# Attention bias of the fast score phase: one wide bias matmul per group, and the widened constant it reads

A Trainium2 kernel in raw Bass, reviewed for correctness before it was run.

## The reference

~~~python
import numpy as np
import jax
import jax.numpy as jnp
def _softmax(x, axis=-1):
    return jax.nn.softmax(x, axis=axis)
def _gelu(x):
    return jax.nn.gelu(x, approximate=True)
def _silu(x):
    return jax.nn.silu(x)
def _sigmoid(x):
    return jax.nn.sigmoid(x)
def _layernorm(x, axis=-1, eps=1e-05):
    m = jnp.mean(x, axis=axis, keepdims=True)
    v = jnp.var(x, axis=axis, keepdims=True)
    return (x - m) / jnp.sqrt(v + eps)
def _scatter_add(tgt, idx, src, axis=0):
    return tgt.at[idx].add(src)
def _segment_sum(src, seg, n):
    return jax.ops.segment_sum(src, seg, n)
kernel_name = 'mk_gnn_resnorm_d4_gnn_r32_4737c1'
def setup_inputs(seed: int=0):
    np.random.seed(seed)
    _w = jnp.asarray
    def _rec_inputs():
        import jax
        import jax.numpy as jnp
        _gk = jax.random.key(seed)
        x = -0.0003713 + 1 * jax.random.normal(jax.random.fold_in(_gk, 1), (3125, 128), jnp.float32)
        _s = jax.random.randint(jax.random.fold_in(_gk, 2), (50000,), 0, 3125, jnp.int32)
        _d = jax.random.randint(jax.random.fold_in(_gk, 3), (50000,), 0, 3125, jnp.int32)
        _loop = jnp.arange(3125, dtype=jnp.int32)
        src = jnp.concatenate([_s, _d, _loop])
        dst = jnp.concatenate([_d, _s, _loop])
        _o = jnp.argsort(dst, stable=True)
        src = src[_o]
        dst = dst[_o]
        edge_attr_3 = 0.000844983 + 0.999762 * jax.random.normal(jax.random.fold_in(_gk, 11), (103125, 3), jnp.float32)
        edge_attr_64 = 0.000102155 + 1.00015 * jax.random.normal(jax.random.fold_in(_gk, 12), (103125, 64), jnp.float32)
        edge_weight = jax.random.uniform(jax.random.fold_in(_gk, 14), (103125,), jnp.float32, 0.0, 0.999999)
        edge_weight1 = jax.random.uniform(jax.random.fold_in(_gk, 15), (103125, 1), jnp.float32, 0.0, 5.99999)
        return (x, src, dst, edge_attr_3, edge_attr_64, edge_weight, edge_weight1)
    x, src, dst, edge_attr_3, edge_attr_64, edge_weight, edge_weight1 = _rec_inputs()
    def _L0_gnn_setup():
        import jax, jax.numpy as jnp
        import numpy as np
        N_NODES = 3125
        N_EDGES = 15625
        IN_CH = 128
        EDGE_CH = 64
        def _glorot(key, shape):
            fan_in, fan_out = (shape[0], shape[1])
            lim = (6.0 / (fan_in + fan_out)) ** 0.5
            return jax.random.uniform(key, shape, jnp.float32, -lim, lim)
        key = jax.random.key(seed)
        ks = jax.random.split(key, 14)
        x = jax.random.normal(ks[0], (N_NODES, IN_CH), jnp.float32)
        edge_index = jax.random.randint(ks[1], (2, N_EDGES), 0, N_NODES, jnp.int64)
        edge_attr = jax.random.normal(ks[2], (N_EDGES, EDGE_CH), jnp.float32)
        timestamps = jax.random.uniform(ks[3], (N_EDGES,), jnp.float32)
        We1 = _glorot(ks[4], (EDGE_CH, 2 * EDGE_CH))
        be1 = jnp.zeros((2 * EDGE_CH,), jnp.float32)
        We2 = _glorot(ks[5], (2 * EDGE_CH, IN_CH))
        be2 = jnp.zeros((IN_CH,), jnp.float32)
        Wt = _glorot(ks[6], (1, IN_CH))
        bt = jnp.zeros((IN_CH,), jnp.float32)
        Wn1 = _glorot(ks[7], (2 * IN_CH, IN_CH))
        bn1 = jnp.zeros((IN_CH,), jnp.float32)
        Wn2 = _glorot(ks[8], (IN_CH, IN_CH))
        bn2 = jnp.zeros((IN_CH,), jnp.float32)
        return {'x': x, 'edge_index': edge_index, 'edge_attr': edge_attr, 'timestamps': timestamps, 'We1': We1, 'be1': be1, 'We2': We2, 'be2': be2, 'Wt': Wt, 'bt': bt, 'Wn1': Wn1, 'bn1': bn1, 'Wn2': Wn2, 'bn2': bn2}
    _L0_gnn_all = _L0_gnn_setup()
    _L0_gnn_in = {k: v for k, v in _L0_gnn_all.items() if k in ('We1', 'be1', 'We2', 'be2', 'Wt', 'bt', 'Wn1', 'bn1', 'Wn2', 'bn2')}
    del _L0_gnn_all
    def _L1_gnn_setup():
        import jax, jax.numpy as jnp
        import numpy as np
        import math
        N = 1250
        E = 20000
        HID = 128
        H = 8
        HD = HID // H
        CUTOFF = 5.0
        LN_EPS = 1e-05
        def _linear_params(key, out_d, in_d):
            k1, k2 = jax.random.split(key)
            s = 1.0 / np.sqrt(in_d)
            W = jax.random.uniform(k1, (out_d, in_d), minval=-s, maxval=s, dtype=jnp.float32)
            b = jax.random.uniform(k2, (out_d,), minval=-s, maxval=s, dtype=jnp.float32)
            return (W, b)
        key = jax.random.key(seed)
        ks = jax.random.split(key, 12)
        x = jax.random.normal(ks[0], (N, HID), dtype=jnp.float32)
        edge_index = jax.random.randint(ks[1], (2, E), 0, N, dtype=jnp.int64)
        edge_vec = jax.random.normal(ks[2], (E, 3), dtype=jnp.float32)
        edge_length = jax.random.uniform(ks[3], (E, 1), dtype=jnp.float32) * 6.0
        Wq, bq = _linear_params(ks[4], HID, HID)
        Wk, bk = _linear_params(ks[5], HID, HID)
        Wv, bv = _linear_params(ks[6], HID, HID)
        We1, be1 = _linear_params(ks[7], HID, 1)
        We2, be2 = _linear_params(ks[8], H, HID)
        Wo, bo = _linear_params(ks[9], HID, HID)
        ln_g = jnp.ones((HID,), jnp.float32)
        ln_b = jnp.zeros((HID,), jnp.float32)
        return {'x': x, 'edge_vec': edge_vec, 'edge_length': edge_length, 'Wq': Wq, 'bq': bq, 'Wk': Wk, 'bk': bk, 'Wv': Wv, 'bv': bv, 'We1': We1, 'be1': be1, 'We2': We2, 'be2': be2, 'Wo': Wo, 'bo': bo, 'ln_g': ln_g, 'ln_b': ln_b, 'edge_index': edge_index}
    _L1_gnn_all = _L1_gnn_setup()
    _L1_gnn_in = {k: v for k, v in _L1_gnn_all.items() if k in ('Wq', 'bq', 'Wk', 'bk', 'Wv', 'bv', 'We1', 'be1', 'We2', 'be2', 'Wo', 'bo', 'ln_g', 'ln_b')}
    del _L1_gnn_all
    def _L2_gnn_setup():
        import jax, jax.numpy as jnp
        import numpy as np
        N = 50000
        E = 25000
        IN_DIM = 128
        OUT_DIM = 128
        key = jax.random.key(seed)
        k1, k2, k3, k4, k5, k6 = jax.random.split(key, 6)
        x = jax.random.normal(k1, (N, IN_DIM), dtype=jnp.float32)
        edge_index = jax.random.randint(k2, (2, E), 0, N, dtype=jnp.int64)
        bound = 1.0 / np.sqrt(IN_DIM)
        w_self = jax.random.uniform(k3, (OUT_DIM, IN_DIM), minval=-bound, maxval=bound, dtype=jnp.float32)
        b_self = jax.random.uniform(k4, (OUT_DIM,), minval=-bound, maxval=bound, dtype=jnp.float32)
        w_neigh = jax.random.uniform(k5, (OUT_DIM, IN_DIM), minval=-bound, maxval=bound, dtype=jnp.float32)
        b_neigh = jax.random.uniform(k6, (OUT_DIM,), minval=-bound, maxval=bound, dtype=jnp.float32)
        return {'x': x, 'edge_index': edge_index, 'w_self': w_self, 'b_self': b_self, 'w_neigh': w_neigh, 'b_neigh': b_neigh}
    _L2_gnn_all = _L2_gnn_setup()
    _L2_gnn_in = {k: v for k, v in _L2_gnn_all.items() if k in ('w_self', 'b_self', 'w_neigh', 'b_neigh')}
    del _L2_gnn_all
    def _L3_gnn_setup():
        import jax, jax.numpy as jnp
        import numpy as np
        N_NODES = 3125
        IN_CH = 128
        HID_CH = 128
        N_EDGES = 50000
        def gcn_conv(x, edge_index, W, b):
            n = x.shape[0]
            loops = jnp.arange(n, dtype=edge_index.dtype)
            row = jnp.concatenate([edge_index[0], loops])
            col = jnp.concatenate([edge_index[1], loops])
            deg = jax.ops.segment_sum(jnp.ones_like(col, dtype=x.dtype), col, num_segments=n)
            dinv = jnp.where(deg > 0, jax.lax.rsqrt(deg), 0.0)
            norm = dinv[row] * dinv[col]
            h = x @ W
            msg = h[row] * norm[:, None]
            out = jax.ops.segment_sum(msg, col, num_segments=n)
            return out + b
        def mish(x):
            return x * jnp.tanh(jax.nn.softplus(x))
        key = jax.random.key(seed)
        k1, k2, k3, k4 = jax.random.split(key, 4)
        x = jax.random.normal(k1, (N_NODES, IN_CH), dtype=jnp.float32)
        edge_index = jax.random.randint(k2, (2, N_EDGES), 0, N_NODES, dtype=jnp.int64)
        limit = float(np.sqrt(6.0 / (IN_CH + HID_CH)))
        W = jax.random.uniform(k3, (IN_CH, HID_CH), minval=-limit, maxval=limit, dtype=jnp.float32)
        b = jnp.zeros((HID_CH,), dtype=jnp.float32)
        return {'x': x, 'edge_index': edge_index, 'W': W, 'b': b}
    _L3_gnn_all = _L3_gnn_setup()
    _L3_gnn_in = {k: v for k, v in _L3_gnn_all.items() if k in ('W', 'b')}
    del _L3_gnn_all
    return {'x': x, 'src': src, 'dst': dst, 'edge_attr_3': edge_attr_3, 'edge_attr_64': edge_attr_64, 'edge_weight': edge_weight, 'edge_weight1': edge_weight1, 'L0_gnn_We1': _L0_gnn_in['We1'], 'L0_gnn_be1': _L0_gnn_in['be1'], 'L0_gnn_We2': _L0_gnn_in['We2'], 'L0_gnn_be2': _L0_gnn_in['be2'], 'L0_gnn_Wt': _L0_gnn_in['Wt'], 'L0_gnn_bt': _L0_gnn_in['bt'], 'L0_gnn_Wn1': _L0_gnn_in['Wn1'], 'L0_gnn_bn1': _L0_gnn_in['bn1'], 'L0_gnn_Wn2': _L0_gnn_in['Wn2'], 'L0_gnn_bn2': _L0_gnn_in['bn2'], 'L1_gnn_Wq': _L1_gnn_in['Wq'], 'L1_gnn_bq': _L1_gnn_in['bq'], 'L1_gnn_Wk': _L1_gnn_in['Wk'], 'L1_gnn_bk': _L1_gnn_in['bk'], 'L1_gnn_Wv': _L1_gnn_in['Wv'], 'L1_gnn_bv': _L1_gnn_in['bv'], 'L1_gnn_We1': _L1_gnn_in['We1'], 'L1_gnn_be1': _L1_gnn_in['be1'], 'L1_gnn_We2': _L1_gnn_in['We2'], 'L1_gnn_be2': _L1_gnn_in['be2'], 'L1_gnn_Wo': _L1_gnn_in['Wo'], 'L1_gnn_bo': _L1_gnn_in['bo'], 'L1_gnn_ln_g': _L1_gnn_in['ln_g'], 'L1_gnn_ln_b': _L1_gnn_in['ln_b'], 'L2_gnn_w_self': _L2_gnn_in['w_self'], 'L2_gnn_b_self': _L2_gnn_in['b_self'], 'L2_gnn_w_neigh': _L2_gnn_in['w_neigh'], 'L2_gnn_b_neigh': _L2_gnn_in['b_neigh'], 'L3_gnn_W': _L3_gnn_in['W'], 'L3_gnn_b': _L3_gnn_in['b']}
def reference(x, src, dst, edge_attr_3, edge_attr_64, edge_weight, edge_weight1, L0_gnn_We1, L0_gnn_be1, L0_gnn_We2, L0_gnn_be2, L0_gnn_Wt, L0_gnn_bt, L0_gnn_Wn1, L0_gnn_bn1, L0_gnn_Wn2, L0_gnn_bn2, L1_gnn_Wq, L1_gnn_bq, L1_gnn_Wk, L1_gnn_bk, L1_gnn_Wv, L1_gnn_bv, L1_gnn_We1, L1_gnn_be1, L1_gnn_We2, L1_gnn_be2, L1_gnn_Wo, L1_gnn_bo, L1_gnn_ln_g, L1_gnn_ln_b, L2_gnn_w_self, L2_gnn_b_self, L2_gnn_w_neigh, L2_gnn_b_neigh, L3_gnn_W, L3_gnn_b):
    import jax
    import jax.numpy as jnp
    def _L0_gnn_ref(x, edge_index, edge_attr, timestamps, We1, be1, We2, be2, Wt, bt, Wn1, bn1, Wn2, bn2):
        import jax, jax.numpy as jnp
        import numpy as np
        N_NODES = 3125
        N_EDGES = 15625
        IN_CH = 128
        EDGE_CH = 64
        def _glorot(key, shape):
            fan_in, fan_out = (shape[0], shape[1])
            lim = (6.0 / (fan_in + fan_out)) ** 0.5
            return jax.random.uniform(key, shape, jnp.float32, -lim, lim)
        ts = timestamps[:, None]
        ef = jax.nn.relu(edge_attr @ We1 + be1) @ We2 + be2
        tw = jax.nn.sigmoid(ts @ Wt + bt)
        ef = ef * tw
        row, col = (edge_index[0], edge_index[1])
        combined = jnp.concatenate([x[row], ef], axis=1)
        msg = jax.nn.relu(combined @ Wn1 + bn1) @ Wn2 + bn2
        out = jax.ops.segment_sum(msg, col, num_segments=x.shape[0])
        return out + x
    def _L1_gnn_ref(x, edge_vec, edge_length, Wq, bq, Wk, bk, Wv, bv, We1, be1, We2, be2, Wo, bo, ln_g, ln_b, edge_index):
        import jax, jax.numpy as jnp
        import numpy as np
        import math
        N = 1250
        E = 20000
        HID = 128
        H = 8
        HD = HID // H
        CUTOFF = 5.0
        LN_EPS = 1e-05
        def _linear_params(key, out_d, in_d):
            k1, k2 = jax.random.split(key)
            s = 1.0 / np.sqrt(in_d)
            W = jax.random.uniform(k1, (out_d, in_d), minval=-s, maxval=s, dtype=jnp.float32)
            b = jax.random.uniform(k2, (out_d,), minval=-s, maxval=s, dtype=jnp.float32)
            return (W, b)
        row, col = (edge_index[0], edge_index[1])
        n = x.shape[0]
        q = (x @ Wq.T + bq).reshape(n, H, HD)
        k = (x @ Wk.T + bk).reshape(n, H, HD)
        v = (x @ Wv.T + bv).reshape(n, H, HD)
        attn = jnp.einsum('ehd,ehd->eh', q[row], k[col]) / math.sqrt(HD)
        edge_bias = jax.nn.silu(edge_length @ We1.T + be1) @ We2.T + be2
        attn = attn + edge_bias
        cut = 0.5 * (jnp.cos(edge_length * math.pi / CUTOFF) + 1.0)
        cut = cut * (edge_length < CUTOFF).astype(jnp.float32)
        attn = attn * cut
        attn_exp = jnp.exp(attn - jnp.max(attn, axis=0, keepdims=True))
        attn_sum = jax.ops.segment_sum(attn_exp, row, num_segments=n)
        attn = attn_exp / (attn_sum[row] + 1e-08)
        out = jax.ops.segment_sum(attn[:, :, None] * v[col], row, num_segments=n)
        out = out.reshape(n, HID) @ Wo.T + bo
        h = x + out
        mu = jnp.mean(h, axis=-1, keepdims=True)
        var = jnp.mean(jnp.square(h - mu), axis=-1, keepdims=True)
        return (h - mu) / jnp.sqrt(var + LN_EPS) * ln_g + ln_b
    def _L2_gnn_ref(x, edge_index, w_self, b_self, w_neigh, b_neigh):
        import jax, jax.numpy as jnp
        import numpy as np
        N = 50000
        E = 25000
        IN_DIM = 128
        OUT_DIM = 128
        src = edge_index[0]
        dst = edge_index[1]
        n = x.shape[0]
        agg = jax.ops.segment_sum(x[src], dst, num_segments=n)
        deg = jax.ops.segment_sum(jnp.ones((src.shape[0],), dtype=x.dtype), dst, num_segments=n)
        deg = jnp.maximum(deg, 1.0)[:, None]
        mean_neigh = agg / deg
        return x @ w_self.T + b_self + mean_neigh @ w_neigh.T + b_neigh
    def _L3_gnn_ref(x, edge_index, W, b):
        import jax, jax.numpy as jnp
        import numpy as np
        N_NODES = 3125
        IN_CH = 128
        HID_CH = 128
        N_EDGES = 50000
        def gcn_conv(x, edge_index, W, b):
            n = x.shape[0]
            loops = jnp.arange(n, dtype=edge_index.dtype)
            row = jnp.concatenate([edge_index[0], loops])
            col = jnp.concatenate([edge_index[1], loops])
            deg = jax.ops.segment_sum(jnp.ones_like(col, dtype=x.dtype), col, num_segments=n)
            dinv = jnp.where(deg > 0, jax.lax.rsqrt(deg), 0.0)
            norm = dinv[row] * dinv[col]
            h = x @ W
            msg = h[row] * norm[:, None]
            out = jax.ops.segment_sum(msg, col, num_segments=n)
            return out + b
        def mish(x):
            return x * jnp.tanh(jax.nn.softplus(x))
        return mish(gcn_conv(x, edge_index, W, b))
    edge_index = jnp.stack([src, dst])
    x = _layernorm(x + _L0_gnn_ref(x, edge_index, edge_attr_64, edge_weight, L0_gnn_We1, L0_gnn_be1, L0_gnn_We2, L0_gnn_be2, L0_gnn_Wt, L0_gnn_bt, L0_gnn_Wn1, L0_gnn_bn1, L0_gnn_Wn2, L0_gnn_bn2), axis=-1)
    x = _layernorm(x + _L1_gnn_ref(x, edge_attr_3, edge_weight1, L1_gnn_Wq, L1_gnn_bq, L1_gnn_Wk, L1_gnn_bk, L1_gnn_Wv, L1_gnn_bv, L1_gnn_We1, L1_gnn_be1, L1_gnn_We2, L1_gnn_be2, L1_gnn_Wo, L1_gnn_bo, L1_gnn_ln_g, L1_gnn_ln_b, edge_index), axis=-1)
    x = _layernorm(x + _L2_gnn_ref(x, edge_index, L2_gnn_w_self, L2_gnn_b_self, L2_gnn_w_neigh, L2_gnn_b_neigh), axis=-1)
    x = _layernorm(x + _L3_gnn_ref(x, edge_index, L3_gnn_W, L3_gnn_b), axis=-1)
    return x
_drawn_inputs = setup_inputs
def setup_inputs(seed=0):
    import zlib
    import numpy as np
    out = dict(_drawn_inputs(seed))
    spreads = {'L0_gnn_be1': (0.0, 0.278),
     'L0_gnn_be2': (0.0, 0.1),
     'L0_gnn_bt': (0.0, 2.0),
     'L0_gnn_bn1': (0.0, 0.1),
     'L0_gnn_bn2': (0.0, 0.1),
     'L1_gnn_ln_g': (1.0, 0.2),
     'L1_gnn_ln_b': (0.0, 0.1),
     'L3_gnn_b': (0.0, 0.1)}
    factors = {'edge_weight': 106.552,
     'edge_weight1': 8.0,
     'L0_gnn_Wt': 8.0,
     'L1_gnn_Wq': 8.0,
     'L1_gnn_bq': 27.245,
     'L1_gnn_Wk': 8.0,
     'L1_gnn_bk': 64.0,
     'L1_gnn_bv': 4.601,
     'L1_gnn_We1': 8.0,
     'L1_gnn_be1': 8.0,
     'L1_gnn_We2': 8.0,
     'L1_gnn_be2': 179.797,
     'L1_gnn_bo': 2.735}
    for name, (base, spread) in spreads.items():
        noise = np.random.default_rng([zlib.crc32(name.encode()), seed]).standard_normal(out[name].shape)
        drawn = base * np.exp(spread * noise) if base else spread * noise
        out[name] = jnp.asarray(drawn.astype(out[name].dtype))
    for name, factor in factors.items():
        out[name] = (out[name] * factor).astype(out[name].dtype)
    return out
~~~

## The kernel before

This version passed the check below.

Parts that the change does not touch are left out, as marked.

~~~python
from contextlib import ExitStack
import numpy as np
import concourse.bass as bass
from concourse import mybir
F32 = mybir.dt.float32
BF16 = mybir.dt.bfloat16
F16 = mybir.dt.float16
I32 = mybir.dt.int32
ALU = mybir.AluOpType
ACT = mybir.ActivationFunctionType
AX = mybir.AxisListType.X
P = 125
K = 15
GK = 3
G = K // GK
C = 128
H = 8
W = C + H
TABLES = 5
R = 64
HALF = (13, 12)
FLAG_STEP = 9
LN_EPS = 1e-5
CUTOFF = 5.0
# ... lines 25 to 28 left out
class Gnn:
# ... lines 30 to 40 left out
    def sbuf(self, name, shape, dt):
        return self.nc.sbuf_tensor(self.unique(name), shape, dt)
    def psum(self, name, shape, dt):
        return self.nc.psum_tensor(self.unique(name), shape, dt)
    def sem(self, ctx, name):
        s = ctx.enter_context(self.nc.semaphore(name))
# ... lines 47 to 193 left out
def node_linear(g, name, src, outs):
    nc, NB = g.nc, g.NB
    B = 5
    assert NB % B == 0 and len(outs) <= 3
    with ExitStack() as ph:
# ... lines 199 to 215 left out
        def _(pe):
            pe.sem_inc(turned_ready, 1)
            with pe.Fori(0, NB // B) as i:
# ... lines 219 to 225 left out
                for o, (weight, _, _) in enumerate(outs):
                    for b in range(B):
                        ins = pe.matmul(out_ps[o][:, b, :], turned[:, b, :], weight[:], start=True, stop=True)
                ins.then_inc(product_ready, 1)
        @block.vector
# ... lines 231 to 296 left out
def collect_sums(g, total, scratch, tables):
    nc, NB, N = g.nc, g.NB, g.N
    with ExitStack() as ph:
# ... lines 300 to 302 left out
        B = len(scratch) if scratch else 1
# ... lines 304 to 318 left out
class Scatter:
# ... lines 320 to 351 left out
    def key_rows_and_sums(self, pe, s):
# ... lines 353 to 360 left out
        for i in range(G):
# ... lines 362 to 364 left out
            for k in range(GK):
                t = i * GK + k
                ins = pe.matmul(self.sum_ps[:, k * W:(k + 1) * W], self.same[:, t, :], self.msg[:, t, :],
                                start=True, stop=True)
            ins.then_inc(self.summed, 1)
    def sums_to_sbuf(self, act, s):
# ... lines 371 to 421 left out
def edges_l0(g):
# ... lines 423 to 426 left out
    D = ea_dram.shape[3]
    with ExitStack() as ph:
# ... lines 429 to 454 left out
        def _(pe):
# ... lines 456 to 458 left out
            with pe.Fori(0, S) as s:
                for i in range(G):
# ... lines 461 to 468 left out
                    pe.matmul(ts_ps[:, 0:GK * P], t["Wt_row"][:], ts_tiles[:, i * GK:(i + 1) * GK, :],
                              start=True, stop=True).then_inc(ts_spread, 1)
                for i in range(G):
                    pe.wait_ge(eaT_out, s * G + (i + 2))
                    pe.wait_ge(h1_out, s * G + (i + 1))
                    pe.matmul(h1_ps[:, 0:GK * P], t["L0_gnn_We1"][:],
                              eaT[:, i * GK:(i + 1) * GK, :].rearrange("c k p -> c (k p)"),
                              start=True, stop=True).then_inc(h1_ready, 1)
                for i in range(G):
                    pe.wait_ge(h1_out, s * G + (i + 2))
                    pe.wait_ge(ef_out, s * G + (i + 1))
                    pe.matmul(ef_ps[:, 0:GK * P], t["L0_gnn_We2"][:],
                              h1T[:, i * GK:(i + 1) * GK, :].rearrange("c k p -> c (k p)"),
                              start=True, stop=True).then_inc(ef_ready, 1)
                for i in range(G):
                    pe.wait_ge(ef_out, s * G + (i + 2))
                    pe.wait_ge(added, s * G + (i + 1))
                    for k in range(GK):
                        ins = pe.matmul(pre_ps[0:P, k * C:(k + 1) * C], efT[:, i * GK + k, :], t["Wn1_edge"][:],
                                        start=True, stop=True)
                    ins.then_inc(pre_ready, 1)
                sc.key_rows_and_sums(pe, s)
# ... lines 491 to 556 left out
def edges_l1_scores(g):
    nc, S, t = g.nc, g.S, g.t
    len_dram = g.ins["edge_weight1"].rearrange("(s n) o -> s (n o)", n=P * K)
    with ExitStack() as ph:
# ... lines 561 to 563 left out
        row = sb("len_row", [1, P * K])
        hidT = sb("hidT", [C, K, P])
        dots = sb("dots", [P, K, H])
        len_ps = ph.enter_context(g.psum("len_ps", [C, 512], F32))
        bias_ps = ph.enter_context(g.psum("bias_ps", [P, GK, H], F32))
        sem = lambda name: g.sem(ph, name)
        row_in, spread, hid_out = sem("row_in"), sem("spread"), sem("hid_out")
# ... lines 571 to 579 left out
        def _(pe):
            pe.sem_inc(spread, 1)
            with pe.Fori(0, S) as s:
                for i in range(G):
                    pe.wait_ge(row_in, 16 * s + 16)
                    pe.wait_ge(hid_out, s * G + (i + 1))
                    pe.matmul(len_ps[:, 0:GK * P], t["We1_row"][:], row_tiles[:, i * GK:(i + 1) * GK, :],
                              start=True, stop=True).then_inc(spread, 1)
                for i in range(G):
                    pe.wait_ge(hid_out, s * G + (i + 2))
                    pe.wait_ge(scored, s * G + (i + 1))
                    for k in range(GK):
                        pe.matmul(bias_ps[:, k, :], hidT[:, i * GK + k, :], t["L1_gnn_We2_T"][:], start=True, stop=False)
                        ins = pe.matmul(bias_ps[:, k, :], t["ones"][0:1, 0:P], t["be2_row"][:], start=False, stop=True)
                    ins.then_inc(bias_ready, 1)
        @block.scalar
        def _(act):
            act.sem_inc(hid_out, 1)
            with act.Fori(0, S) as s:
                act.wait_ge(bias_ready, s * G + 1)
                for i in range(G):
                    act.wait_ge(spread, s * G + (i + 2))
                    act.activation(hidT[:, i * GK:(i + 1) * GK, :].rearrange("c k p -> c (k p)"), len_ps[:, 0:GK * P],
                                   ACT.Silu, bias=t["L1_gnn_be1"][:, 0:1]).then_inc(hid_out, 1)
        @block.vector
        def _(dve):
# ... lines 606 to 609 left out
            with dve.Fori(0, S) as s:
                for i in range(G):
# ... lines 612 to 624 left out
                    dve.scalar_tensor_tensor(out=dots[:, at, :], in0=dots[:, at, :], scalar=float((C // H) ** -0.5),
                                             in1=bias_ps[:], op0=ALU.mult, op1=ALU.add).then_inc(chain, 1)
                    dve.wait_ge(chain, step + 3)
                    dve.sem_inc(scored, 1)
# ... lines 629 to 683 left out
def head_maximum(g):
    nc = g.nc
    with ExitStack() as ph:
# ... lines 687 to 703 left out
        def _(pe):
            pe.wait_ge(dve_step, 1)
            pe.transpose(ps[0:H, 0, 0:P], m[:], g.t["ident"][0:P, 0:P]).then_inc(pe_step, 1)
            pe.wait_ge(dve_step, 3)
            pe.matmul(ps[:, 1, 0:H], g.t["ones"][0:H, 0:P], diag[:], start=True, stop=True).then_inc(pe_step, 1)
def edges_simple(g, table, key_from, key_to, weighted):
    nc, S, t = g.nc, g.S, g.t
# ... lines 711 to 841 left out
def general_gnn(g):
# ... lines 843 to 860 left out
            ("dve", lambda e: e.tensor_tensor(scr[:], bcast(count[:], C), rows(t["L0_gnn_bn2"][:], NB), ALU.mult)),
            ("dve", lambda e: e.scalar_tensor_tensor(out=scr[:], in0=x[:], scalar=2.0, in1=scr[:], op0=ALU.mult, op1=ALU.add)),
        ])
        node_linear(g, "l0", hid, [(t["L0_gnn_Wn2"], scr, scr)])
        layer_norm(g, scr, hid, dst=x)
    g.clear_semaphores()
    with ExitStack() as lay:
        g.scores = sb(lay, "scores", [P, S * K, H])
        g.top = sb(lay, "top", [P, H])
        with ExitStack() as ph:
            qkv = [sb(ph, n, [P, NB, C]) for n in ("q_sb", "k_sb", "v_sb")]
            node_linear(g, "qkv", x, [(t[f"L1_gnn_W{n}_T"], t[f"L1_gnn_b{n}"], o) for n, o in zip("qkv", qkv)])
            to_table(g, list(zip((g.q, g.k, g.v), qkv)))
            clear_tables(g)
        with ExitStack() as ph:
            g.cut = sb(ph, "cut", [P, S * K])
            cutoff(g)
            g.clear_semaphores()
            edges_l1_scores(g)
        head_maximum(g)
        edges_simple(g, g.v, "dst", "src", weighted=True)
    with ExitStack() as ph:
        attention_out(g, ph, g.sums)
    to_table(g, [(g.x2, x)])
    clear_tables(g)
    g.clear_semaphores()
    edges_simple(g, g.x2, "src", "dst", weighted=False)
    with ExitStack() as ph:
        total = sb(ph, "total", [P, NB, W])
        part = [sb(ph, f"part{i}", [P, NB, W]) for i in range(2)]
        hid, scr, per = sb(ph, "hid", [P, NB, C]), sb(ph, "scr", [P, NB, C]), sb(ph, "per", [P, NB])
        collect_sums(g, total, part, g.sums)
        degrees(g, per)
        on_vector(g, [
            ("dve", lambda e: e.tensor_tensor(hid[:], total[:, :, 0:C], bcast(per[:], C), ALU.mult)),
            ("dve", lambda e: e.tensor_tensor(scr[:], x[:], rows(t["b_l2"][:], NB), ALU.add)),
        ])
        node_linear(g, "l2n", hid, [(t["L2_gnn_w_neigh_T"], scr, scr)])
        node_linear(g, "l2s", x, [(t["L2_gnn_w_self_T"], scr, scr)])
        layer_norm(g, scr, hid, dst=x)
    with ExitStack() as lay:
        h3 = sb(lay, "h3_sb", [P, NB, C])
        zero_row = sb(lay, "zero_row", [P, C])
        on_vector(g, [("dve", lambda e: e.memset(zero_row[:], 0.0))])
        node_linear(g, "h3", x, [(t["L3_gnn_W"], zero_row, h3)])
        on_vector(g, [("dve", lambda e: e.tensor_tensor(h3[:], h3[:], bcast(dinv[:], C), ALU.mult))])
        to_table(g, [(g.h3, h3)])
        clear_tables(g)
        g.clear_semaphores()
        edges_simple(g, g.h3, "src", "dst", weighted=False)
        total = sb(lay, "total", [P, NB, W])
        part = [sb(lay, f"part{i}", [P, NB, W]) for i in range(2)]
        hid = sb(lay, "hid", [P, NB, C])
        collect_sums(g, total, part, g.sums)
        convolution_out(g, total[:, :, 0:C], h3, hid)
    g.clear_semaphores()
def windows(g, ctx):
    nc, S, ins, t = g.nc, g.S, g.ins, g.t
    L = P * K
    keep = lambda name, shape, dt=F32: ctx.enter_context(g.sbuf(name, shape, dt))
    t["rank_f"] = keep("rank_f", [P, S, K])
    t["cell_f"] = keep("cell_f", [P, S, K])
    t["block_f"] = keep("block_f", [P, S, K])
    t["first4"] = keep("first4", [P, S * K, 4], BF16)
    t["node_i"] = keep("node_i", [R, S + 1], I32)
    t["iota_r"] = keep("iota_r", [P, R])
    t["iota_h"] = keep("iota_h", [P, HALF[0] * R], F16)
    t["part_f"] = keep("part_f", [P, 1])
    t["Wt9"] = keep("Wt9", [9, C], BF16)
    t["We1_9"] = keep("We1_9", [9, C], BF16)
    t["be2_3"] = keep("be2_3", [3, H], BF16)
    t["ones_b"] = keep("ones_b", [3, P], BF16)
    t["fast_ok"] = keep("fast_ok", [1, 1], I32)
    dram = lambda name, shape, dt=F32: nc.dram_tensor(name, shape, dt, kind="Internal").ap()
    rank_dram, first_dram = dram("rank_dram", (S, L)), dram("first_dram", (S, L))
    g.rank_rows = dram("rank_rows", (S, L), BF16)
    g.time9, g.len9 = dram("time9", (S, 9, L), BF16), dram("len9", (S, 9, L), BF16)
    wt9_dram, we9_dram = dram("wt9_dram", (3, 3, C), BF16), dram("we9_dram", (3, 3, C), BF16)
    be3_dram = dram("be3_dram", (3, H), BF16)
    with ExitStack() as ph:
        sb = lambda name, shape, dt=F32: ph.enter_context(g.sbuf(name, shape, dt))
        raw = sb("raw", [S, L], I32)
        d, change, rank = sb("d", [S, L]), sb("change", [S, L]), sb("rank", [S, L])
        rank_b = sb("rank_b", [S, K, P], BF16)
        bad, worse = sb("bad", [S, 1]), sb("worse", [S, 1])
        row = {n: sb(n + "_in", [S, L]) for n in ("time", "len")}
        rest = sb("rest", [S, K, P])
        parts = {n: sb(n + "_parts", [S, 3, L], BF16) for n in ("time", "len")}
        wrest = sb("wrest", [1, C])
        wparts = {n: sb(n + "_parts", [1, 3, C], BF16) for n in ("Wt_row", "We1_row")}
        bparts = sb("be2_parts", [1, 3, H], BF16)
        loaded, chain, pool_done = g.sem(ph, "win_loaded"), g.sem(ph, "win_chain"), g.sem(ph, "win_pool")
        ready, stored, back = g.sem(ph, "win_ready"), g.sem(ph, "win_stored"), g.sem(ph, "win_back")
        turned, consts_in = g.sem(ph, "win_turned"), g.sem(ph, "win_consts_in")
        ints = sb("ints", [P, S, K], I32)
        quot, over, hi6 = sb("quot", [P, S, K]), sb("over", [P, S, K]), sb("hi6", [P, S, K])
        firsts = sb("firsts", [P, S, K])
        flag_ps = ph.enter_context(g.psum("flag_ps", [1, 512], F32))
        flag_f = sb("flag_f", [1, 1])
        iota_i = sb("iota_i", [P, HALF[0] * R], I32)
        block = ph.enter_context(nc.Block())
        @block.sync
        def _(sp):
            sp.dma_start(raw[:], ins["dst"].rearrange("(s n) -> s n", n=L)).then_inc(loaded, 16)
            sp.dma_start(row["time"][:], ins["edge_weight"].rearrange("(s n) -> s n", n=L)).then_inc(loaded, 16)
            sp.dma_start(row["len"][:], ins["edge_weight1"].rearrange("(s n) o -> s (n o)", n=L)).then_inc(loaded, 16)
            sp.wait_ge(ready, 1)
            sp.dma_start(rank_dram, rank[:]).then_inc(stored, 16)
            sp.dma_start(first_dram, change[:]).then_inc(stored, 16)
            sp.dma_start(g.rank_rows, rank_b[:].rearrange("s k p -> s (k p)")).then_inc(stored, 16)
            sp.wait_ge(stored, 48)
            sp.dma_start(t["rank_f"][:], rank_dram.rearrange("s (p k) -> p s k", k=K)).then_inc(back, 16)
            sp.dma_start(firsts[:], first_dram.rearrange("s (p k) -> p s k", k=K)).then_inc(back, 16)
            sp.wait_ge(ready, 2)
            for j in range(3):
                sp.dma_start(g.time9[:, 3 * j:3 * j + 3, :], parts["time"][:]).then_inc(stored, 16)
                sp.dma_start(g.len9[:, 3 * j:3 * j + 3, :], parts["len"][:]).then_inc(stored, 16)
                sp.dma_start(wt9_dram[:, j, :].unsqueeze(0), wparts["Wt_row"][:]).then_inc(stored, 16)
                sp.dma_start(we9_dram[:, j, :].unsqueeze(0), wparts["We1_row"][:]).then_inc(stored, 16)
            sp.dma_start(be3_dram.unsqueeze(0), bparts[:]).then_inc(stored, 16)
            sp.wait_ge(stored, 48 + 13 * 16)
            sp.dma_start(t["Wt9"][:], wt9_dram.rearrange("i j c -> (i j) c")).then_inc(consts_in, 16)
            sp.dma_start(t["We1_9"][:], we9_dram.rearrange("i j c -> (i j) c")).then_inc(consts_in, 16)
            sp.dma_start(t["be2_3"][:], be3_dram).then_inc(consts_in, 16)
            sp.wait_ge(consts_in, 3 * 16)
            sp.wait_ge(back, 2 * 16)
        @block.gpsimd
        def _(pool):
            pool.iota(iota_i[:], pattern=[[1, HALF[0] * R]], base=0, channel_multiplier=0).then_inc(pool_done, 1)
        @block.tensor
        def _(pe):
            pe.wait_ge(chain, FLAG_STEP)
            pe.transpose(flag_ps[0:1, 0:S], bad[:], t["ident"][0:S, 0:S]).then_inc(turned, 1)
        @block.vector
        def _(dve):
            link = Chain(dve, chain)
            dve.wait_ge(loaded, 48)
            link(dve.tensor_copy(d[:], raw[:]))
            link(dve.memset(change[:, 0:1], 0.0))
            link(dve.tensor_tensor(change[:, 1:L], d[:, 1:L], d[:, 0:L - 1], ALU.not_equal))
            link(dve.memset(rest[:], 0.0))
            link(dve.tensor_tensor_scan(rank[:], change[:], rest[:].rearrange("s k p -> s (k p)"), 0.0,
                                        ALU.add, ALU.add))
            link(dve.tensor_tensor(rest[:].rearrange("s k p -> s (k p)")[:, 1:L], d[:, 1:L], d[:, 0:L - 1], ALU.is_lt))
            link(dve.tensor_reduce(bad[:], rest[:].rearrange("s k p -> s (k p)"), AX, ALU.max))
            link(dve.tensor_scalar(worse[:], rank[:, L - 1:L], float(R) - 0.5, None, ALU.is_gt))
            link(dve.tensor_tensor(bad[:], bad[:], worse[:], ALU.max))
            assert link.n == FLAG_STEP
            link(dve.memset(change[:, 0:1], 1.0))
            dve.tensor_copy(rank_b[:], rank[:].rearrange("s (p k) -> s k p", k=K)).then_inc(ready, 1)
            dve.wait_ge(turned, 1)
            link(dve.tensor_reduce(flag_f[:], flag_ps[0:1, 0:S], AX, ALU.max))
            link(dve.tensor_scalar(flag_f[:], flag_f[:], -1.0, 1.0, ALU.mult, ALU.add))
            link(dve.tensor_copy(t["fast_ok"][:], flag_f[:]))
            def split(parts_of, x, left):
                for j in range(3):
                    link(dve.tensor_copy(parts_of(j), x if j == 0 else left))
                    if j < 2:
                        link(dve.tensor_tensor(left, x if j == 0 else left, parts_of(j), ALU.subtract))
            for n in ("time", "len"):
                split(lambda j: parts[n][:, j, :].rearrange("s (k p) -> s k p", k=K),
                      row[n][:].rearrange("s (p k) -> s k p", k=K), rest[:])
            for n in ("Wt_row", "We1_row"):
                split(lambda j: wparts[n][:, j, :], t[n][:], wrest[:])
            split(lambda j: bparts[:, j, :], t["be2_row"][:], wrest[:, 0:H])
            link(dve.memset(t["ones_b"][:], 1.0))
            dve.sem_inc(ready, 1)
            dve.wait_ge(pool_done, 1)
            link(dve.tensor_copy(t["iota_h"][:], iota_i[:]))
            link(dve.tensor_copy(t["iota_r"][:], iota_i[:, 0:R]))
            link(dve.tensor_scalar(t["part_f"][:], t["trash"][:], -float(g.N), None, ALU.add))
            link(dve.memset(t["node_i"][:, S:S + 1], 0))
            link(dve.tensor_scalar(quot[:], t["src_f"][:], 1.0 / g.NB, None, ALU.mult))
            link(dve.tensor_copy(ints[:], quot[:]))
            link(dve.tensor_copy(quot[:], ints[:]))
            link(dve.scalar_tensor_tensor(out=over[:], in0=quot[:], scalar=-float(g.NB), in1=t["src_f"][:],
                                          op0=ALU.mult, op1=ALU.add))
            link(dve.tensor_scalar(hi6[:], over[:], 0.0, None, ALU.is_lt))
            link(dve.tensor_tensor(t["block_f"][:], quot[:], hi6[:], ALU.subtract))
            link(dve.scalar_tensor_tensor(out=over[:], in0=hi6[:], scalar=float(g.NB), in1=over[:],
                                          op0=ALU.mult, op1=ALU.add))
            dve.wait_ge(back, 32)
            link(dve.scalar_tensor_tensor(out=t["cell_f"][:], in0=over[:], scalar=float(R), in1=t["rank_f"][:],
                                          op0=ALU.mult, op1=ALU.add))
            link(dve.tensor_scalar(quot[:], t["dst_f"][:], 1.0 / 64, None, ALU.mult))
            link(dve.tensor_copy(ints[:], quot[:]))
            link(dve.tensor_copy(quot[:], ints[:]))
            link(dve.tensor_scalar(hi6[:], quot[:], 64.0, None, ALU.mult))
            link(dve.tensor_tensor(over[:], t["dst_f"][:], hi6[:], ALU.subtract))
            f4 = lambda j: t["first4"][:, :, j:j + 1].rearrange("p (s k) o -> p s (k o)", k=K)
            link(dve.tensor_tensor(f4(0), hi6[:], firsts[:], ALU.mult))
            link(dve.tensor_tensor(f4(1), over[:], firsts[:], ALU.mult))
            link(dve.tensor_copy(f4(2), firsts[:]))
            link(dve.memset(t["first4"][:, :, 3:4], 1.0))
def edge_loop(eng, S, body, apart):
    for s in range(apart):
        body(s, s, False)
    with eng.Fori(apart, S - 1) as s:
        body(s, apart, False)
    body(S - 1, apart, True)
def there(s, S):
    return 0 <= s < S if isinstance(s, int) else True
def wait_count(eng, sem, n):
    if not isinstance(n, int) or n > 0:
# ... lines 1065 to 1080 left out
def fast_l0(g):
    nc, S, t = g.nc, g.S, g.t
    ea_dram = g.ins["edge_attr_64"].rearrange("(s p k) c -> s p k c", p=P, k=K)
    D = ea_dram.shape[3]
    table = g.fast_sums[0][0]
    with ExitStack() as ph:
# ... lines 1087 to 1093 left out
        msg = sb("msg", [P, K, C])
        ones_f, ones_b = sb("onehot_f", [P, K, R]), sb("onehot_b", [P, K, R], BF16)
        sumT = sb("sumT", [C, R])
        found = sb("found", [R, 4])
# ... lines 1098 to 1139 left out
        def _(pe):
# ... lines 1141 to 1147 left out
            def spread(s, i, n):
                pe.wait_ge(ts_in[i], 16 * s + 16)
                wait_count(pe, gate_out, n)
                pe.matmul(ts_ps[:, 0:GK * P], t["Wt9"][:], ts[:, i * GK * P:(i + 1) * GK * P],
                          start=True, stop=True).then_inc(ts_spread, 1)
            def first(s, i, n):
                pe.wait_ge(eaT_out, n + 1)
                wait_count(pe, h1_out, n)
                pe.matmul(h1_ps[:, 0:GK * P], t["L0_gnn_We1"][:], flat(eaT, i), start=True, stop=True)\
                    .then_inc(h1_ready, 1)
            def second(s, i, n):
                pe.wait_ge(h1_out, n + 1)
                wait_count(pe, ef_out, n)
                pe.matmul(ef_ps[:, 0:GK * P], t["L0_gnn_We2"][:], flat(h1T, i), start=True, stop=True)\
                    .then_inc(ef_ready, 1)
            def before_relu(s, i, n):
                pe.wait_ge(ef_out, n + 1)
                wait_count(pe, added, n)
                for k in range(GK):
                    ins = pe.matmul(pre_ps[0:P, k * C:(k + 1) * C], efT[:, i * GK + k, :], t["Wn1_edge"][:],
                                    start=True, stop=True)
                ins.then_inc(pre_ready, 1)
            def add_up(s, i, n):
# ... lines 1171 to 1175 left out
                for k in range(i * GK, (i + 1) * GK):
                    pe.matmul(sum_ps[:, 0:R], msg[:, k, :], ones_f[:, k, :], start=(k == 0), stop=(k == K - 1))
                    ins = pe.matmul(found_ps[0:R, 0:4], ones_b[:, k, :],
                                    t["first4"][:, bass.ds(s * K + k, 1), :].rearrange("p o j -> p (o j)"),
                                    start=(k == 0), stop=(k == K - 1))
                ins.then_inc(summed, 1)
            def rows_through(s, i, n):
                pe.wait_ge(sumT_out, s + 1)
                wait_count(pe, row_out, s)
                pe.matmul(row_ps[0:R, 0:C], sumT[:], t["L0_gnn_Wn2"][:], start=True, stop=True).then_inc(row_ready, 1)
            def slot(s, i):
                on(first, s, i, 3, S)
# ... lines 1188 to 1235 left out
        def _(dve):
# ... lines 1237 to 1253 left out
            def ranks(s, i, n):
                wait_count(dve, summed, n - G + 1)
                rank = t["rank_f"][:, bass.ds(s, 1), grp(i)].rearrange("p o k -> p (o k)")
                dve.tensor_tensor(ones_f[:, grp(i), :], rows(t["iota_r"][:], GK), bcast(rank, R), ALU.is_equal)
                dve.tensor_tensor(ones_b[:, grp(i), :], rows(t["iota_r"][:], GK), bcast(rank, R), ALU.is_equal)\
                    .then_inc(onehot, 1)
            def features(s, i, n):
# ... lines 1261 to 1381 left out
        wait_count(dve, self.summed, n - G + 1)
        for k in range(i * GK, (i + 1) * GK):
            ins = dve.tensor_scalar(self.cell[:, k, :], t["iota_h"][:, 0:self.n],
                                    t["cell_f"][:, bass.ds(s, 1), k:k + 1].rearrange("p o k -> p (o k)"),
                                    None, ALU.is_equal)
        ins.then_inc(self.ready, 1)
    def products(self, pe, s, i, n):
        m = self.n // 2
        pe.wait_ge(self.ready, n + 1)
        pe.wait_ge(self.blocks, n + 1)
        if i == 0:
            wait_count(pe, self.copied, s)
        for k in range(i * GK, (i + 1) * GK):
            for b in range(2):
                ins = pe.matmul(self.ps[:, b, 0:m], self.block[:, k, :], self.cell[:, k, b * m:(b + 1) * m],
                                start=(k == 0), stop=(k == K - 1))
        ins.then_inc(self.summed, 1)
    def copy_out(self, act, s, i, n):
        act.wait_ge(self.summed, s * G + G)
        wait_count(act, self.stored, 16 * s)
        act.copy(self.out[:].rearrange("p (b m) -> p b m", b=2), self.ps[:, :, 0:self.n // 2]).then_inc(self.copied, 1)
    def store(self, sp, s, i, n):
        at = R * HALF[0] * self.half
        sp.wait_ge(self.copied, s + 1)
        sp.dma_start(self.g.counts[bass.ds(s, 1), :, at:at + self.n].rearrange("o p n -> (o p) n"), self.out[:])\
            .then_inc(self.stored, 16)
def shift_cells(g):
    on_vector(g, [("dve", lambda e: e.tensor_scalar(g.t["cell_f"][:], g.t["cell_f"][:], -float(HALF[0] * R), None,
                                                    ALU.add))])
def fast_l1_scores(g):
    nc, S, t = g.nc, g.S, g.t
    with ExitStack() as ph:
        sb = lambda name, shape, dt=F32: ph.enter_context(g.sbuf(name, shape, dt))
        sem = lambda name: g.sem(ph, name)
        ex, ct = Expand(g, ph, g.k3), Counts(g, ph, 0)
        q, q_slot = sb("q_got", [P, K, C]), sb("q_slot", [P, K], I32)
        row, hidT, dots = sb("len_row", [9, K * P], BF16), sb("hidT", [C, K, P]), sb("dots", [P, K, H])
        prod = sb("prod", [P, GK, C])
        len_ps = ph.enter_context(g.psum("len_ps", [C, 512], F32))
        bias_ps = [ph.enter_context(g.psum(f"bias_ps{b}", [P, GK, H], F32)) for b in range(2)]
        row_in, spread, hid_out, bias_ready = [sem(f"row_in{i}") for i in range(G)], sem("len_spread"), sem("hid_out"), sem("bias_ready")
        reduced, scored, cut_done, staged, tick = sem("reduced"), sem("scored"), sem("cut_done"), sem("staged"), sem("pool_tick")
        arrived, a_base = g.arrived[0], g.arrived_so_far[0]
        g.arrived_so_far[0] += 16 * GK * S
        block = ph.enter_context(nc.Block())
        grp = lambda i: slice(i * GK, (i + 1) * GK)
        @block.sync
        def _(sp):
            def load(s, i, n):
                wait_count(sp, spread, n - G + 1)
                at = slice(i * GK * P, (i + 1) * GK * P)
                sp.dma_start(row[:, at], g.len9[bass.ds(s, 1), :, at].rearrange("o j n -> (o j) n")).then_inc(row_in[i], 16)
                ex.load(sp, s, i, n)
            def slot(s, i):
                on(load, s, i, G, S)
                if i == 1:
                    on(lambda *a: ct.store(sp, *a), s, i, -G, S)
            slots(sp, S, slot, G)
            ct.store(sp, S - 1, 0, 0)
            sp.wait_ge(ct.stored, 16 * S)
        @block.tensor
        def _(pe):
            def spread_len(s, i, n):
                pe.wait_ge(row_in[i], 16 * s + 16)
                wait_count(pe, hid_out, n)
                pe.matmul(len_ps[:, 0:GK * P], t["We1_9"][:], row[:, i * GK * P:(i + 1) * GK * P],
                          start=True, stop=True).then_inc(spread, 1)
            def bias(s, i, n):
                pe.wait_ge(hid_out, n + 1)
                wait_count(pe, scored, n if i == 0 else n - 1)
                for k in range(GK):
                    pe.matmul(bias_ps[i % 2][:, k, :], hidT[:, i * GK + k, :], t["L1_gnn_We2_T"][:], start=True, stop=False)
                    ins = pe.matmul(bias_ps[i % 2][:, k, :], t["ones_b"][:], t["be2_3"][:], start=False, stop=True)
                ins.then_inc(bias_ready, 1)
            def slot(s, i):
                on(lambda *a: ex.product(pe, *a), s, i, 1, S)
                on(bias, s, i, 1, S)
                on(spread_len, s, i, 2, S)
                on(lambda *a: ct.products(pe, *a), s, i, 0, S)
            slots(pe, S, slot, 2)
        @block.scalar
        def _(act):
            def hidden(s, i, n):
                act.wait_ge(spread, n + 1)
                wait_count(act, bias_ready, n - G + 1)
                act.activation(hidT[:, grp(i), :].rearrange("c k p -> c (k p)"), len_ps[:, 0:GK * P],
                               ACT.Silu, bias=t["L1_gnn_be1"][:, 0:1]).then_inc(hid_out, 1)
            def slot(s, i):
                if i == 0:
                    on(lambda *a: ct.copy_out(act, *a), s, i, -G, S)
                if i == G - 1:
                    on(lambda *a: ex.copy(act, *a), s, i, 1, S)
                on(hidden, s, i, 2, S)
                on(lambda *a: ct.blocks_of(act, *a), s, i, 1, S)
            slots(act, S, slot, 2)
            ct.copy_out(act, S - 1, 0, 0)
        @block.vector
        def _(dve):
            def score(s, i, n):
                dve.wait_ge(ex.spread, n + 1)
                dve.wait_ge(arrived[i], 16 * GK * s + (a_base + 16 * GK))
                dve.tensor_tensor(prod[:], q[:, grp(i), :],
                                  ex.ps[i % 2][:, 0:GK * C].rearrange("p (k c) -> p k c", k=GK), ALU.mult)\
                    .then_inc(ex.used, 1)
            def reduce(s, i, n):
                dve.wait_ge(ex.used, n + 1)
                dve.tensor_reduce(dots[:, grp(i), :].rearrange("p k h -> p (k h)"),
                                  prod[:].rearrange("p k (h d) -> p (k h) d", h=H), AX, ALU.add).then_inc(reduced, 1)
            def add_bias(s, i, n):
                dve.wait_ge(reduced, n + 1)
                dve.wait_ge(bias_ready, n + 1)
                dve.scalar_tensor_tensor(out=dots[:, grp(i), :], in0=dots[:, grp(i), :],
                                         scalar=float((C // H) ** -0.5), in1=bias_ps[i % 2][:],
                                         op0=ALU.mult, op1=ALU.add).then_inc(scored, 1)
            def cut_off(s, i, n):
                dve.wait_ge(scored, n + 1)
                dve.tensor_tensor(g.scores[:, bass.ds(s * K + i * GK, GK), :], dots[:, grp(i), :],
                                  bcast(g.cut[:, bass.ds(s * K + i * GK, GK)], H), ALU.mult).then_inc(cut_done, 1)
            def stage(s, i, n):
                dve.tensor_copy(q_slot[:, grp(i)], t["src_i"][:, bass.ds(s, 1), grp(i)]
                                .rearrange("p o k -> p (o k)")).then_inc(staged, 1)
            def slot(s, i):
                on(stage, s, i, G, S)
                on(score, s, i, 1, S)
                on(lambda *a: ex.onehot(dve, *a), s, i, 3, S)
                on(reduce, s, i, 1, S)
                if i == 1:
                    on(lambda *a: ex.stage(dve, *a), s, i, G, S)
                on(lambda *a: ct.cells_of(dve, *a), s, i, 1, S)
                on(add_bias, s, i, 1, S)
                on(cut_off, s, i, 0, S)
            slots(dve, S, slot, G)
            dve.wait_ge(cut_done, S * G)
        @block.gpsimd
        def _(pool):
            def gather(s, i, n):
                pool.wait_ge(staged, n + 1)
                wait_count(pool, ex.used, n - G + 1)
                pool.sem_inc(tick, 1)
                for k in range(i * GK, (i + 1) * GK):
                    pool.indirect_dma_start(out=q[:, k, :], out_offset=None, in_=g.q[:, :],
                                            in_offset=bass.IndirectOffsetOnAxis(ap=q_slot[:, k:k + 1], axis=0))\
                        .then_inc(arrived[i], 16)
# ... lines 1525 to 1530 left out
def fast_l1_messages(g):
    nc, S, t = g.nc, g.S, g.t
    tables = g.fast_sums[1]
    T = len(tables)
    assert T == GK
    BEYOND = 8192.0
    assert g.N + P < BEYOND
    with ExitStack() as ph:
# ... lines 1539 to 1569 left out
        def _(pe):
# ... lines 1571 to 1578 left out
            def tile_products(s, i, n):
# ... lines 1580 to 1582 left out
                for k in range(GK):
                    ins = pe.matmul(sum_ps[i % 2][0:P, k * W:(k + 1) * W], same[:, i * GK + k, :],
                                    msg[:, i * GK + k, :], start=True, stop=True)
                ins.then_inc(summed, 1)
            def slot(s, i):
# ... lines 1588 to 1697 left out
def fast_sum_neighbours(g, x3, weight, tables):
    nc, S, NB, t = g.nc, g.S, g.NB, g.t
    WB = 5
    CB = 5
    steps, chunks = S // WB, NB // CB
    T = len(tables)
    assert S % WB == 0 and NB % CB == 0
    with ExitStack() as ph:
# ... lines 1706 to 1733 left out
        def _(pe):
            def body(s, before, last):
# ... lines 1736 to 1745 left out
                for w in range(WB):
                    ins = pe.matmul(row_ps[:, w // 4, (w % 4) * C:(w % 4 + 1) * C], aggT[:, w * R:(w + 1) * R], weight[:],
                                    start=True, stop=True)
                ins.then_inc(row_ready, 1)
            edge_loop(pe, steps, body, 1)
# ... lines 1751 to 1885 left out
def gnn(nc, ins, out):
    g = Gnn(nc, ins, out)
    N, NB, S = g.N, g.NB, g.S
    table = lambda name, n, w, dt=F32: nc.dram_tensor(name, (n, w), dt, kind="Internal").ap()
# ... lines 1890 to 1895 left out
    g.counts = nc.dram_tensor("counts_dram", (S, P, NB * R), F16, kind="Internal").ap()
    with ExitStack() as ctx:
        g.scattered = [ctx.enter_context(nc.semaphore(f"scattered{u}")) for u in range(TABLES)]
        g.arrived = [[ctx.enter_context(nc.semaphore(f"arrived{w}{i}")) for i in range(G)] for w in range(2)]
# ... lines 1900 to 1915 left out
_INS = ["x", "src", "dst", "edge_attr_64", "edge_weight", "edge_weight1",
# ... lines 1917 to 1922 left out
def kernel(**inputs):
# ... lines 1924 to 1926 left out
    from concourse.bass_utils import run_bass_kernel_spmd as _run
    nc = _bacc.Bacc("TRN2", target_bir_lowering=False, num_devices=1)
    arrays, args = {}, {}
    for name in _INS:
        a = _np.ascontiguousarray(inputs[name])
        arrays[f"in_{name}_dram"] = a
        args[name] = nc.dram_tensor(f"in_{name}_dram", a.shape, _mybir.dt.from_np(a.dtype), kind="ExternalInput").ap()
    out = nc.dram_tensor("out_dram", inputs["x"].shape, _mybir.dt.float32, kind="ExternalOutput").ap()
# ... lines 1935 to 1938 left out
~~~

## The change

The bias row `be2`, held as three bf16 parts, used to be added by one small matmul per tile, three per group. The new version repeats the row GK times along the free axis of `be2_3` and opens each group's PSUM accumulation with a single matmul that covers all `GK * H` columns. The per-tile products of `hidT` with `L1_gnn_We2_T` then accumulate on top. This removes two matmuls per group of three tiles, with the same sums.

~~~diff
--- before.py
+++ after.py
@@ -927,9 +927,9 @@
     t["iota_h"] = keep("iota_h", [P, HALF[0] * R], F16)
     t["part_f"] = keep("part_f", [P, 1])
     t["Wt9"] = keep("Wt9", [9, C], BF16)
     t["We1_9"] = keep("We1_9", [9, C], BF16)
-    t["be2_3"] = keep("be2_3", [3, H], BF16)
+    t["be2_3"] = keep("be2_3", [3, GK * H], BF16)
     t["ones_b"] = keep("ones_b", [3, P], BF16)
     t["fast_ok"] = keep("fast_ok", [1, 1], I32)
     dram = lambda name, shape, dt=F32: nc.dram_tensor(name, shape, dt, kind="Internal").ap()
     rank_dram, first_dram = dram("rank_dram", (S, L)), dram("first_dram", (S, L))
@@ -980,9 +980,10 @@
             sp.dma_start(be3_dram.unsqueeze(0), bparts[:]).then_inc(stored, 16)
             sp.wait_ge(stored, 48 + 13 * 16)
             sp.dma_start(t["Wt9"][:], wt9_dram.rearrange("i j c -> (i j) c")).then_inc(consts_in, 16)
             sp.dma_start(t["We1_9"][:], we9_dram.rearrange("i j c -> (i j) c")).then_inc(consts_in, 16)
-            sp.dma_start(t["be2_3"][:], be3_dram).then_inc(consts_in, 16)
+            for k in range(GK):
+                sp.dma_start(t["be2_3"][:, k * H:(k + 1) * H], be3_dram).then_inc(consts_in, 16)
             sp.wait_ge(consts_in, 3 * 16)
             sp.wait_ge(back, 2 * 16)
         @block.gpsimd
         def _(pool):
@@ -1448,11 +1449,13 @@
                           start=True, stop=True).then_inc(spread, 1)
             def bias(s, i, n):
                 pe.wait_ge(hid_out, n + 1)
                 wait_count(pe, scored, n if i == 0 else n - 1)
+                pe.matmul(bias_ps[i % 2][:].rearrange("p k h -> p (k h)"), t["ones_b"][:], t["be2_3"][:],
+                          start=True, stop=False)
                 for k in range(GK):
-                    pe.matmul(bias_ps[i % 2][:, k, :], hidT[:, i * GK + k, :], t["L1_gnn_We2_T"][:], start=True, stop=False)
-                    ins = pe.matmul(bias_ps[i % 2][:, k, :], t["ones_b"][:], t["be2_3"][:], start=False, stop=True)
+                    ins = pe.matmul(bias_ps[i % 2][:, k, :], hidT[:, i * GK + k, :], t["L1_gnn_We2_T"][:],
+                                    start=False, stop=True)
                 ins.then_inc(bias_ready, 1)
             def slot(s, i):
                 on(lambda *a: ex.product(pe, *a), s, i, 1, S)
                 on(bias, s, i, 1, S)
~~~

## The check

The check is the build for the chip, then a run in the instruction-level simulator with its race detector on. The run must end, and the outputs must be finite and agree with the reference within bounds. The ways it can end:

A. it passes
B. a data race: two accesses to the same memory (SBUF, PSUM or DRAM) that nothing orders, a PSUM bank conflict among them
C. a semaphore race: a wait that different increments can meet, or an increment or clear that is not ordered with a wait and can change what the wait sees
D. deadlock or hang: instructions wait on each other for ever, whether the build finds the cycle, the simulator stops, or the run times out
E. NaN or inf turns up in an output or on the way
F. wrong values: finite, but they differ from the reference by more than the check allows
G. a read of memory that was never written or still holds another tile's data, or an access out of bounds
H. the build refuses the kernel: no space, an operand or instruction that the hardware rules do not allow, or a check of the builder such as low-precision accumulation
I. the chip stops the program with an error

## The review, before the run

**PSUM accumulation.** The opening matmul writes `bias_ps[i % 2]` over 125 partitions and 24 columns with `start=True`. That clears the bank's written-bits on those quadrants and sets them for all 24 columns. The three following matmuls use `start=False` on columns 0-7, 8-15 and 16-23, so each adds to the bias. No second `start=True` falls inside the group. On the chip the intermediate `stop=True` flags do not affect accumulation, as the Trainium skill's page on PSUM states. Safe on the chip.

**Shapes and dtypes.** `ones_b` is [3, 125] and `be2_3` is [3, 24], both bf16, so the contraction is over 3 partitions and the output is [125, 24]. The flattened view of `bias_ps` is contiguous. The other products stay fp32. Bf16 and fp32 matmuls already shared one group before the change; only the order of the addends differs. Safe.

**Bank reuse.** `wait_count(pe, scored, n if i == 0 else n - 1)` still precedes the first write. Banks run 0,1,0,1,0 over i, so i = 0 follows another use of bank 0 and waits for all n earlier groups. Other groups need only n - 1. Safe.

**hidT and bias_ready.** `pe.wait_ge(hid_out, n + 1)` stands before the whole group. `bias_ready` is raised once per group by the last tile's matmul, and PE completes matmuls in order. The counts seen by ScalarE and VectorE are unchanged. Safe.

**Stores before the constants.** Three stores, then 3*4 + 1 = 13 more, give 48 + 208. `sp.wait_ge(stored, 48 + 13 * 16)` covers them, so `be3_dram` is complete before it is read. The three loads write disjoint columns and cover all 24. Safe.

**consts_in.** This is the place that deserves the least trust. Previously three DMAs each added 16, for a total of 48, and the wait asked for `3 * 16`. Now `Wt9`, `We1_9` and three pieces of `be2_3` each add 16, so the total is 80. The wait is still `sp.wait_ge(consts_in, 3 * 16)`.

All five DMAs are issued with no wait between them. The Trainium skill's DMA page says that completion is not FIFO per issuing engine and that transfers in flight on one semaphore can fill each other's counts. The value 48 can therefore be met by any three of the five, or by partial increments of all five. Nothing says which destinations have landed.

No later line of this block closes this. `sp.wait_ge(back, 2 * 16)` covers only `rank_f` and `firsts`, and no other wait on `consts_in` follows. The block then ends with up to two increments of 16 still to come. The explicit completion waits at the ends of other blocks, such as `sp.wait_ge(ct.stored, 16 * S)`, suggest that leaving a block does not wait for SP's DMAs.

Two further hazards follow:
- `consts_in` belongs to the phase's `ExitStack` and may be cleared or reused while its last increments are unordered with that.
- This wait gives PE's later reads of `t["Wt9"]`, `t["We1_9"]` and `t["be2_3"]` no happens-before edge from every load. Even if the queue were treated as FIFO, the wait would not cover columns 8-23 of `be2_3`.

The needed wait is `(2 + GK) * 16`, which is 80.

**Which report comes first.** The ambiguous wait executes in `windows`, before any consumer of these tables. The semaphore report should therefore precede any data race on `be2_3` or `Wt9`. Wrong values are unlikely in practice, since the transfers are tiny and the consumers run later, but the race detector judges ordering.

Chances: A 6%, B 16%, C 73%, D 1%, E 0.5%, F 1%, G 1%, H 1%, I 0.5%.

Forecast: C

## The result

The version failed with a semaphore race.

~~~text
SemaphoreRace: SP (I-182) waits for semaphore $127 win_consts_in >= 48, which can be met by SP (I-176) (incremented it to 16), SP (I-177) (incremented it to 32), SP (I-178) (incremented it to 48) and also by SP (I-178) (incremented it to 48), SP (I-179) (incremented it to 64), SP (I-180) (incremented it to 80): on hardware the wait may pass after either.
~~~

## The repair

A later version passed the same check. Against the failing version:

~~~diff
--- before.py
+++ after.py
@@ -977,19 +977,19 @@
                 sp.dma_start(g.len9[:, 3 * j:3 * j + 3, :], parts["len"][:]).then_inc(stored, 16)
                 sp.dma_start(wt9_dram[:, j, :].unsqueeze(0), wparts["Wt_row"][:]).then_inc(stored, 16)
                 sp.dma_start(we9_dram[:, j, :].unsqueeze(0), wparts["We1_row"][:]).then_inc(stored, 16)
             sp.dma_start(be3_dram.unsqueeze(0), bparts[:]).then_inc(stored, 16)
             sp.wait_ge(stored, 48 + 13 * 16)
             sp.dma_start(t["Wt9"][:], wt9_dram.rearrange("i j c -> (i j) c")).then_inc(consts_in, 16)
             sp.dma_start(t["We1_9"][:], we9_dram.rearrange("i j c -> (i j) c")).then_inc(consts_in, 16)
             for k in range(GK):
                 sp.dma_start(t["be2_3"][:, k * H:(k + 1) * H], be3_dram).then_inc(consts_in, 16)
-            sp.wait_ge(consts_in, 3 * 16)
+            sp.wait_ge(consts_in, (2 + GK) * 16)
             sp.wait_ge(back, 2 * 16)
         @block.gpsimd
         def _(pool):
             pool.iota(iota_i[:], pattern=[[1, HALF[0] * R]], base=0, channel_multiplier=0).then_inc(pool_done, 1)
         @block.tensor
         def _(pe):
             pe.wait_ge(chain, FLAG_STEP)
             pe.transpose(flag_ps[0:1, 0:S], bad[:], t["ident"][0:S, 0:S]).then_inc(turned, 1)
         @block.vector
@@ -1448,19 +1448,19 @@
                 pe.matmul(len_ps[:, 0:GK * P], t["We1_9"][:], row[:, i * GK * P:(i + 1) * GK * P],
                           start=True, stop=True).then_inc(spread, 1)
             def bias(s, i, n):
                 pe.wait_ge(hid_out, n + 1)
                 wait_count(pe, scored, n if i == 0 else n - 1)
                 pe.matmul(bias_ps[i % 2][:].rearrange("p k h -> p (k h)"), t["ones_b"][:], t["be2_3"][:],
                           start=True, stop=False)
                 for k in range(GK):
                     ins = pe.matmul(bias_ps[i % 2][:, k, :], hidT[:, i * GK + k, :], t["L1_gnn_We2_T"][:],
-                                    start=False, stop=True)
+                                    start=False, stop=(k == GK - 1))
                 ins.then_inc(bias_ready, 1)
             def slot(s, i):
                 on(lambda *a: ex.product(pe, *a), s, i, 1, S)
                 on(bias, s, i, 1, S)
                 on(spread_len, s, i, 2, S)
                 on(lambda *a: ct.products(pe, *a), s, i, 0, S)
             slots(pe, S, slot, 2)
         @block.scalar
         def _(act):
~~~

## Which parts matter

Each of these was run through the same check:

- only the part of the repair at lines 1457 to 1457 (from `start=False, stop=True)`) of the failing version: failed with a semaphore race, as before

## Why

The change turns one constant load into GK loads but leaves the wait that counted them. In `windows`, the SP engine now issues five DMAs on `consts_in`: one for `t["Wt9"]`, one for `t["We1_9"]`, and GK = 3 from

`sp.dma_start(t["be2_3"][:, k * H:(k + 1) * H], be3_dram).then_inc(consts_in, 16)`

Each adds 16, so the semaphore ends at 5 * 16 = 80. The next line is still

`sp.wait_ge(consts_in, 3 * 16)`

Before the change there were three DMAs, and 48 was the full total, which only all three together could reach. After it, 48 is a partial total.

The message matches this count. The five instructions it names, I-176 to I-180, are listed as raising the semaphore to 16, 32, 48, 64 and 80, which are five increments of 16 in issue order. The wait, I-182, asks for 48.

No wait stands between the five DMAs, so nothing orders their completions. The tool gives two sets that each sum to 48: I-176, I-177, I-178, and I-178, I-179, I-180. Taking whole DMAs, any three of the five would do. When the wait passes, SP therefore cannot know which of `Wt9`, `We1_9` and the three column pieces of `be2_3` have landed.

No later line of `windows` closes the gap. `sp.wait_ge(back, 2 * 16)` counts only the loads of `rank_f` and `firsts`, and `windows` holds no other wait on `consts_in`.

The repair that matters for this race is

`sp.wait_ge(consts_in, (2 + GK) * 16)`

It asks for 80, the sum of all the increments, so no smaller set of DMAs can meet it. This is a cure and not a way to quiet the check. Once the wait passes, all five transfers have landed, and the count follows GK if the number of pieces changes.

The other edit, `stop=(k == GK - 1)` in place of `stop=True`, does not touch `consts_in`. The version with that edit alone failed with the same semaphore race, so it does not remove this fault.

The wait edit was not run by itself. The passing version had both edits. The one report printed from the failing run is the race, so it does not show whether the simulator would have objected to `stop=True` on the first two tiles of a group. For the chip, the page on PSUM that the review cites says the last-matmul flag has no observable effect. Whether a data race on `be2_3` or on another of the constants would have been reported after this one is not settled either (not run).

## On a chip

The same hazard exists on hardware: the Trainium skill's page on DMA bandwidth and descriptors says that completion is not FIFO per issuing engine, and that DMAs in flight on one semaphore can fill each other's counts, so SP may pass at 48 while some of these constants are still stale. Wrong values follow if a later matmul reads them before the remaining transfers land, and a late increment could also disturb a later use of the semaphore if it is cleared or reused; no chip run is shown.

## The review in hindsight

The review named the fault, the line and the letter. The deciding step was counting the new increments against the unchanged constant: "so the total is 80. The wait is still `sp.wait_ge(consts_in, 3 * 16)`". It then asked which sets could make 48, "any three of the five", and looked for a later wait that would close the gap. Its proposed value of `(2 + GK) * 16` is the one in the repair.

It also placed the semaphore report ahead of any data race on the tables, and the report printed is the semaphore race. Any follow-on data race remains untested.

One step is weaker than it reads. The intermediate `stop=True` flags were marked safe from a statement about hardware, while the check is a simulator. The later version changed those flags too, and no run shows whether the simulator needed that.

## What to carry to other kernels

When a change splits one DMA into several on a shared semaphore, recount every wait on that semaphore: compare the value waited for with the sum of all increments that can have been issued by then. If DMAs in flight together can push the count past the value waited for, a subset of them, or on a chip partial increments of several, may satisfy the wait, since DMAs of one issuing engine need not complete in order. Derive the wait from the same constant as the loop that issues the DMAs, as `(2 + GK) * 16` does.
